# A change to a kernel

A Trainium2 kernel in raw Bass. Each change is traced through the code before it is run; then its result is given, and at the end why.

## The inputs

From the reference program:

~~~python
kernel_name = 'mk_prb_d2_jaxref_r8_95a273'
~~~

The reference program's inputs, by name, type and shape:

~~~text
L0_attn_x: float32 [2, 1024, 256]
L0_attn_W_rvk: float32 [768, 256]
L0_attn_W_out: float32 [256, 256]
L0_attn_time_decay: float32 [256]
L0_attn_time_first: float32 [256]
L0_ffn_Wr: float32 [256, 4]
L0_ffn_br: float32 [4]
L0_ffn_Wg: float32 [4, 256, 1024]
L0_ffn_Wu: float32 [4, 256, 1024]
L0_ffn_Wd: float32 [4, 1024, 256]
L1_attn_block_values: float32 [128, 64, 64, 16]
L1_attn_cols: int32 [128]
L1_attn_rows: int32 [128]
L1_ffn_weight: float32 [256, 256]
L1_ffn_rram_variation: float32 [256, 256]
~~~

## The kernel

This version passes the check below. Parts that the changes do not touch are left out, as marked.

~~~python
from contextlib import ExitStack
import numpy as np
import concourse.bass as bass
from concourse import mybir
F32 = mybir.dt.float32
I32 = mybir.dt.int32
F32R = mybir.dt.float32r
ALU = mybir.AluOpType
ACT = mybir.ActivationFunctionType
AX = mybir.AxisListType
ds = bass.ds
P = 128
BATCH, SEQ, C = 2, 1024, 256
NT = BATCH * SEQ // P
KC = C // P
NE, FF = 4, 1024
# ... lines 17 to 19 left out
QT = 512
ROUNDS = BATCH * SEQ // QT
NBLK, BS, KS = 128, 64, 16
NROW = SEQ // BS
TAPS = KS // 2
XW = C + KS
MACROS = 8
BW = KS * BS // 2
MW = 2 * BW
TRASH = MACROS * TAPS * 2
RING = 4
TH_X, TH_W, SC_W = 0.33, 0.2, 0.6
EPS = 1e-5
# ... lines 33 to 35 left out
RP = 6
# ... lines 37 to 39 left out
def build(nc, x, w_rvk, w_out, decay, first, w_r, b_r, w_g, w_u, w_d, blocks, cols, rows, w_t, rram, out):
# ... lines 41 to 44 left out
    with ExitStack() as ctx:
        place = {}
        def sb(name, shape, dt=F32):
            place[name] = -(-nc.sbuf_base // 32) * 32
            return ctx.enter_context(nc.sbuf_tensor(name, shape, dt))
# ... lines 50 to 53 left out
        def sem(name):
            return ctx.enter_context(nc.semaphore(name))
# ... lines 56 to 73 left out
        acc_cols = MACROS * MW
        acc = sb("acc", [P, acc_cols + MW])
        x_in = big[:, 0:NT * C].rearrange("p (i c) -> p i c", i=NT)
        xn = big[:, per_e:per_e + NT * C].rearrange("p (i c) -> p i c", i=NT)
        acc_runs = acc[:, :].rearrange("p (g o) -> p g o", o=BS)
        acc_taps = acc[:, 0:acc_cols].rearrange("p (g j w) -> p g j w", g=MACROS, j=TAPS)
        ring = sb("ring", [P, RING, BW])
        wk = big[:, NE * per_e:]
        opq = wk[:, per_r:per_r + STATE * (QT + 1)].rearrange("p (a t) -> p a t", a=STATE)
        o0 = per_r + STATE * (QT + 1)
        b1, b2 = (wk[:, o0 + n * QT:o0 + (n + 1) * QT] for n in range(2))
        b3 = opq[:, 1, 1:QT + 1]
# ... lines 86 to 99 left out
        wrvk_sb = big[:, w_at:w_at + KC * 3 * C].rearrange("p (k c) -> p k c", k=KC)
        wr_sb = sb("wr_sb", [P, KC, NE])
        br_sb = sb("br_sb", [P, NE])
        dec = sb("dec", [P, KC])
        wv = sb("wv", [P, KC])
        uv = sb("uv", [P, KC])
        carry = sb("carry", [P, KC, ROUNDS + 2, STATE])
        hs = sb("hs", [P, 2, KC])
        cab = sb("cab", [P, 2, KC])
        ident = sb("ident", [P, P])
        ident_r = sb("ident_r", [P, P], F32R)
        before = th[:, 0, 0:P]
        after = h[:, 0:P]
        zero = h[:, P:P + C]
        iota = h_t[:, 0, :]
        iota_r = h_t[:, 1, :]
        ones = th[:, 0, P:2 * P]
        fold = sb("fold", [P, NE])
        starts = sb("starts", [P, NT])
        tiles = sb("tiles", [P, LOADS])
        rows_i = sb("rows_i", [P, NBLK], I32)
        cols_i = sb("cols_i", [P, NBLK], I32)
        rc_i = sb("rc_i", [P, 2], I32)
        slot_i = sb("slot_i", [P, NBLK], I32)
        spill = sb("spill", [P, NBLK])
        lower = sb("lower", [P, 1])
        rp_i = sb("rp_i", [P, 1], I32)
        srow_i = sb("srow_i", [P, MACROS], I32)
        scol_i = sb("scol_i", [P, MACROS], I32)
        pairs_i = sb("pairs_i", [P, 1], I32)
        pos_i = sb("pos_i", [P, NT], I32)
        eid_i = sb("eid_i", [P, LOADS], I32)
        used_i = sb("used_i", [P, 1], I32)
        top_w = sb("top_w", [P, NT])
# ... lines 134 to 139 stand in the diff
        xqt_r = over("xqt_r", "tr", 0, NT * C).rearrange("p (k n) -> p k n", k=KC)
        wt_hi = over("wt_hi", "big", NE * per_e + o1 + 512, KC * C).rearrange("p (k c) -> p k c", k=KC)
        wt_lo = over("wt_lo", "th", 512, KC * C).rearrange("p (k c) -> p k c", k=KC)
# ... lines 143 to 145 left out
        w_hi = over("w_hi", "big", e2 + NT * P * KC, KC * 3 * C).rearrange("p (k c) -> p k c", k=KC)
        w_lo = over("w_lo", "big", w_at, KC * 3 * C).rearrange("p (k c) -> p k c", k=KC)
        wr_2 = over("wr_2", "big", e2 + NT * P * KC + KC * 3 * C, KC * 2 * NE).rearrange("p (k e) -> p k e", k=KC)
        assert NT * P * KC + KC * 3 * C + KC * 2 * NE <= per_e
        lg_t = big[0:2 * NE, 3 * per_e:3 * per_e + NT * P]
# ... lines 151 to 167 left out
        odd = key
        same = b2[:, 256:384]
        tmp = b2[:, 384:512]
        first_b = b3[:, 0:128]
        gid_d = b3[:, 128:256]
        row_b = b3[:, 256:384]
        col_b = b3[:, 384:512]
        sel = opq[:, 2, 0:MACROS]
        sm = opq[:, 3, 0:16]
        keyc, seenc, firstc, fidx, gid, rowf, colf = (sm[:, n:n + 1] for n in range(7))
        spare = h[:, :].rearrange("p (j q o) -> p j q o", j=TAPS, q=2)
        pg = [bank("pg0"), bank("pg1")]
        pu = [bank("pu0"), bank("pu1")]
        pt = [bank("pt0"), bank("pt1")]
# ... lines 182 to 191 stand in the diff
        s_wt = sem("s_wt")
        s_k = sem("s_k")
        s_p = sem("s_p")
# ... lines 195 to 201 stand in the diff
        s_wh = sem("s_wh")
        s_wl = sem("s_wl")
        s_lt = sem("s_lt")
        s_lc = sem("s_lc")
# ... lines 206 to 211 left out
        s_fb = sem("s_fb")
        s_gp = sem("s_gp")
        s_gd = sem("s_gd")
        s_gt = sem("s_gt")
        s_cv = sem("s_cv")
        s_sc = sem("s_sc")
        s_bk = [sem(f"s_bk{n}") for n in range(RING)]
        s_ba = sem("s_ba")
# ... lines 220 to 232 left out
        s_re = sem("s_re")
# ... lines 234 to 258 left out
        s_za = sem("s_za")
        s_sd2 = sem("s_sd2")
        s_sp = sem("s_sp")
# ... lines 262 to 272 stand in the diff
            def step(eng, ins):
                ins.then_inc(s, 1)
                count[0] += 1
                eng.wait_ge(s, count[0])
# ... lines 277 to 280 left out
        TAIL = LOOP + ROUND_TILES * (ROUNDS - 1)
# ... lines 282 to 297 left out
            for s_, _, more in pairs_:
                eng.sem_inc(s_, more)
        @block.sync
# ... lines 301 to 310 stand in the diff
            sp.dma_start(slots_y[MAYBE * P:MT * P, :].rearrange("(i p) c -> p i c", p=P),
                         zero.unsqueeze(1).to_broadcast([P, MT - MAYBE, C])).then_inc(s_zf, 16)
            def load_part(e, part_):
# ... lines 314 to 316 left out
                sp.dma_start(to.rearrange("p (k f) -> p k f", k=KF if part_ == 2 else KC),
                             from_.rearrange("(k p) f -> p k f", p=P)).then_inc(s_we[e], 16)
            def expert_here(e):
                sp.wait_ge(s_we[e], 48)
# ... lines 321 to 334 stand in the diff
                with sp.Fori(a_, b_) as i:
                    for n in range(RING):
                        refill(RING * i + n, n)
            expert_here(0)
            refills(1, 2)
            sp.wait_ge(s_rv, RP * ROUNDS)
            turn = 2
            for e in (1, 2):
                for q in range(3):
                    load_part(e, q)
                    refills(turn, turn + 1)
                    turn += 1
                if e == 2:
                    expert_here(1)
            refills(turn, turn + 2)
            expert_here(2)
            refills(turn + 2, E3_TURN)
            sp.wait_ge(s_wk, UNIT * KC * (ROUNDS - 1))
# ... lines 353 to 358 left out
            for n in range(full * RING, NBLK):
                refill(n, n % RING)
            sp.wait_ge(s_cv, 1)
            many = sp.value_load(pairs_i[0:1, 0:1], min_val=0, max_val=NBLK)
            with sp.If(many > MACROS):
                sp.wait_ge(s_ht, 2 * MT)
                with sp.Fori(0, NBLK) as n:
                    sp.wait_ge(s_sp, n + 1)
                    for q in range(2):
                        sp.dma_start(spare[:, :, q, :], blocks[ds(n, 1)].rearrange("a p (j o) -> p (a j) o", j=TAPS))\
                            .then_inc(s_sd2, 16)
            for n in range(NT // 2):
                sp.wait_ge(s_fa, 2 * n + 2)
                sp.dma_start(out_v[:, 2 * n:2 * n + 2, :], x1[:, 2 * n:2 * n + 2, :]).then_inc(s_o, 16)
            sp.wait_ge(s_o, 16 * (NT // 2))
        @block.gpsimd
# ... lines 375 to 380 stand in the diff
            step(g, g.memset(lower[64:128, :], 1.0))
            step(g, g.affine_select(out=ident[:, :], in_=ident[:, :], compare_op=ALU.not_equal, fill=1.0,
                                    base=0, pattern=[[-1, P]], channel_multiplier=1))
            step(g, g.affine_select(out=before[:, :], in_=ones[:, :], compare_op=ALU.is_gt, fill=0.0,
                                    base=0, pattern=[[1, P]], channel_multiplier=-1))
            step(g, g.affine_select(out=after, in_=ones[:, :], compare_op=ALU.is_gt, fill=0.0,
# ... lines 387 to 390 left out
                           allow_small_or_imprecise_dtypes=True))
            step(g, g.iota(starts[:, :], pattern=[[P, NT]], base=0, channel_multiplier=0,
                           allow_small_or_imprecise_dtypes=True))
# ... lines 394 to 419 stand in the diff
                add_block(n, n % RING, n // RING + 1)
            g.wait_ge(s_y, MT)
            for n in range(2):
                g.wait_ge(s_ys[n], 16 * ((MT + 1 - n) // 2 + 1))
            for i in range(NT):
                if i == 4:
                    g.memset(xc[:, :, :, 0:KS], 0.0).then_inc(s_zz, 1)
                g.indirect_dma_start(out=yg[:, i, :], out_offset=None, in_=slots_y,
                                     in_offset=bass.IndirectOffsetOnAxis(ap=pos_i[:, i:i + 1], axis=0))\
# ... lines 429 to 467 stand in the diff
                a.wait_ge(s_rv, RP * j + p + 1)
                dst = (kvr_loop[:, j - 1] if j else kvr0[:, 0])[:, c, kind, :]
                if kind == 2:
                    a.activation(dst, src[:, :], ACT.Tanh, scale=0.5).then_inc(s_re, 1)
                else:
                    a.activation(dst, src[:, :], ACT.Copy).then_inc(s_re, 1)
            def exps(n, c):
                a.wait_ge(s_wk, UNIT * n + 3)
                a.activation(b2, b1, ACT.Relu).then_inc(s_ex, 1)
                a.activation(b3, b1, ACT.Relu, scale=-1.0).then_inc(s_ex, 1)
                a.wait_ge(s_ex, EXPS * n + 1)
                a.activation(opq[:, 4, 1:QT + 1], b2, ACT.Exp, scale=-1.0).then_inc(s_ex, 1)
                a.wait_ge(s_ex, EXPS * n + 2)
                a.activation(b3, b3, ACT.Exp, scale=-1.0).then_inc(s_ex, 1)
                a.activation(b1, b2, ACT.Exp, scale=-1.0, bias=hs[:, 1, c:c + 1]).then_inc(s_ex, 1)
            def scaled(n, c):
                a.wait_ge(s_wk, UNIT * n + 4)
                a.wait_ge(s_ex, EXPS * n + 5)
                a.activation(b2, opq[:, 3, 1:QT + 1], ACT.Copy, scale=cab[:, 1, c:c + 1]).then_inc(s_ex, 1)
            def load_slot_tile(s):
                a.dma_start(xs[:, :], slots_x[ds(s * P, P), :]).then_inc(s_xs, 16)
            def slot_tile_out(s, par):
                a.wait_ge(s_xt, s + 1)
                a.activation(xs_t[:, par, :, :], pr[:, 0:KC * P].rearrange("p (k n) -> p k n", k=KC), ACT.Copy)\
                    .then_inc(s_xe, 1)
                load_slot_tile(s + 1)
            def half_t(s, f):
                a.wait_ge(s_tr, 2 * s + f + 1)
                a.activation(h_t[:, 4 * f:4 * f + 4, :], pt[f][:, :].rearrange("p (k n) -> p k n", k=4), ACT.Copy)\
                    .then_inc(s_ht, 1)
            def tanh(s, f):
                a.wait_ge(s_gu, 2 * s + f + 1)
                a.activation(th[:, f, :], pg[f][:, :], ACT.Tanh, scale=0.5).then_inc(s_th, 1)
            def y_out(s, par, reuse):
                a.wait_ge(s_y, s + 1)
                a.wait_ge(s_ys[par], reuse + 16)
                a.activation(y_sb[:, par, :], py[:, 0:C], ACT.Copy).then_inc(s_ye, 1)
                a.wait_ge(s_ye, s + 1)
                a.dma_start(slots_y[ds(s * P, P), :], y_sb[:, par, :]).then_inc(s_ys[par], 16)
            def tile(s, par, unit=None, first_tile=False, stored=None):
                tanh(s, 0)
                if not first_tile:
                    half_t(s - 1, 1)
                slot_tile_out(s + 1, 1 - par)
# ... lines 512 to 514 left out
                if not first_tile:
                    y_out(s - 1, 1 - par, stored)
                half_t(s, 0)
                if unit:
# ... lines 519 to 525 stand in the diff
                if q == EXPS_AT[0]:
                    a.wait_ge(s_hs, 2)
                    a.activation(cab[:, :, :], hs[:, :, :], ACT.Exp).then_inc(s_cab, 1)
# ... lines 529 to 541 stand in the diff
                with a.Fori(0, ROUNDS - 1) as it:
                    for jj in range(ROUND_TILES):
                        u = (it * 2 + (2 + jj // 2), jj // 2) if jj % 2 == 0 else None
                        tile(it * ROUND_TILES + (LOOP + jj), (LOOP + jj) % 2, unit(u),
                             stored=(it * 2 + (LOOP + jj - 1) // 2) * 16)
                for s in range(TAIL, MAYBE):
                    if s == LATE_LOADS:
                        a.wait_ge(s_wk, UNIT * 2 * ROUNDS)
# ... lines 550 to 557 left out
            with a.If(e9 > NE - 2):
                with a.Fori(1, ROUNDS) as j:
# ... lines 560 to 575 left out
            a.activation(ve[:, 0:1], ve[:, 0:1], ACT.Sqrt).then_inc(s_q0, 1)
            def root(m):
                a.wait_ge(s_v1, m + 1)
                a.activation(ve[:, 4 * m:4 * m + 4], ve[:, 4 * m:4 * m + 4], ACT.Sqrt).then_inc(s_q1, 1)
            def normalise(i):
                b, r = i // 8, 2 * (i % 8)
                a.activation(xc[64:128, b, r + 1, KS - 2:KS - 2 + C], x1[64:128, i, :], ACT.Identity,
                             bias=nmr[64:128, i:i + 1], scale=rstd[64:128, i:i + 1]).then_inc(s_lo, 1)
            def shift(i):
                b, r = i // 8, 2 * (i % 8)
                a.wait_ge(s_lo, i + 1)
                a.activation(xc[0:64, b, r + 1, KS - 1:KS - 1 + C], xc[64:128, b, r + 1, KS - 2:KS - 2 + C], ACT.Copy)\
                    .then_inc(s_xca, 1)
                a.wait_ge(s_ln, i + 1)
                a.activation(xc[64:128, b, r, KS - 2:KS - 2 + C], xc[0:64, b, r, KS - 1:KS - 1 + C], ACT.Copy)\
# ... lines 591 to 599 left out
            for i in range(NT):
                a.wait_ge(s_qt, i + 1)
                a.activation(xqt_r[:, :, col_of(i):col_of(i) + P],
                             four[i % 2][:, 0:KC * P].rearrange("p (k n) -> p k n", k=KC), ACT.Copy).then_inc(s_qe, 1)
        @block.tensor
# ... lines 605 to 611 stand in the diff
                        mm = t.transpose(eight[n][:, q:q + P], xn[:, 2 * n + tt, k * P:(k + 1) * P], ident[:, :])
                mm.then_inc(s_tp, 1)
            def piece(j, p, dst):
                c, kind = p // 3, p % 3
                w0 = (2 - kind) * C + c * P
                parts = [(w, src, k) for k in range(KC) for w, src in ((w_hi, x_hi), (w_lo, x_hi), (w_hi, x_lo))]
                for n, (w, src, k) in enumerate(parts):
                    mm = t.matmul(dst[:, :], w[:, k, w0:w0 + P], src[:, k, j * QT:(j + 1) * QT],
                                  start=(n == 0), stop=(n == len(parts) - 1))
# ... lines 621 to 677 stand in the diff
                        mm = t.matmul(dst[:, :], xs_t[:, par, k, :],
                                      big[:, ds(e * per_e + (w_at + k * FF + 512 * f), 512)],
                                      start=(k == 0), stop=(k == KC - 1))
                mm.then_inc(s_gu, 1)
            def turn_h(s, f):
                t.wait_ge(s_h, 2 * s + f + 1)
                for k in range(4):
                    q = 4 * f + k
                    mm = t.transpose(pt[f][:, k * P:(k + 1) * P], h[:, q * P:(q + 1) * P], ident[:, :])
                mm.then_inc(s_tr, 1)
            def turn_slots(s):
                t.wait_ge(s_xs, 16 * (s + 1))
                for k in range(KC):
                    mm = t.transpose(pr[:, k * P:(k + 1) * P], xs[:, k * P:(k + 1) * P], ident[:, :])
                mm.then_inc(s_xt, 1)
            def down(s):
# ... lines 694 to 696 left out
                for k in range(KF):
                    mm = t.matmul(py[:, 0:C], h_t[:, k, :], big[:, ds(e * per_e + (down_at + k * C), C)],
                                  start=(k == 0), stop=(k == KF - 1))
                mm.then_inc(s_y, 1)
            def tile(s, par, first_tile=False):
# ... lines 702 to 704 left out
                if not first_tile:
                    t.wait_ge(s_h, 2 * s - 1)
                gate_up(s, par, 0, e)
                if not first_tile:
                    turn_h(s - 1, 1)
# ... lines 710 to 717 stand in the diff
                else:
                    down(s - 1)
                turn_h(s, 0)
# ... lines 721 to 728 stand in the diff
                for jj in range(ROUND_TILES):
                    tile(it * ROUND_TILES + (LOOP + jj), (LOOP + jj) % 2)
# ... lines 731 to 740 left out
            t.wait_ge(s_wk, UNIT * 2 * ROUNDS)
            def attend(i):
                t.matmul(eight[i // 2][:, C * (i % 2):C * (i % 2) + C], ident[:, :], x1[:, i, :],
                         start=True, stop=False)
                for k in range(KC):
                    mm = t.matmul(eight[i // 2][:, C * (i % 2):C * (i % 2) + C], tr[:, k, col_of(i):col_of(i) + P], wout_sb[:, k, :],
                                  start=False, stop=(k == KC - 1))
                mm.then_inc(s_at, 1)
# ... lines 749 to 754 left out
            def dense(i):
# ... lines 756 to 758 left out
                dst = four[2 + i % 2][:, 0:C]
                parts = [(k, w) for k in range(KC) for w in (wt_hi, wt_lo)]
                for n, (k, w) in enumerate(parts):
                    mm = t.matmul(dst, xqt_r[:, k, col_of(i):col_of(i) + P],
# ... lines 763 to 769 stand in the diff
                t.wait_ge(s_lo, (b + 1) * NT // 2)
                for s in range(MACROS):
                    t.wait_ge(s_a1, NT // 2 if s < MACROS // 2 else NT)
                    if b:
                        t.wait_ge(s_za, s + 1)
                    c = t.value_load(scol_i[0:1, s:s + 1], min_val=0, max_val=NROW - 1)
                    for j in range(TAPS):
                        mm = t.matmul(eight[s][:, 0:C], acc_taps[:, s, j, :],
                                      xc[:, b, ds(c, 1), 2 * j:2 * j + C].rearrange("p a u -> p (a u)"),
                                      start=(j == 0), stop=(j == TAPS - 1))
                    mm.then_inc(s_z1, 1)
            many = t.value_load(pairs_i[0:1, 0:1], min_val=0, max_val=NBLK)
            with t.If(many > MACROS):
                t.wait_ge(s_za, 2 * MACROS)
                t.sem_inc(s_sp, 1)
                with t.Fori(0, NBLK) as n:
                    c = t.value_load(cols_i[0:1, ds(n, 1)], min_val=0, max_val=NROW - 1)
                    t.wait_ge(s_sd2, n * 32 + 32)
                    t.wait_ge(s_sv, n + 1)
                    for j in range(TAPS):
                        mm = t.matmul(pt[0][:, :].rearrange("p (b u) -> p b u", b=BATCH),
                                      spare[:, j, :, :].rearrange("p q o -> p (q o)"),
                                      xc[:, :, ds(c, 1), 2 * j:2 * j + C].rearrange("p b a u -> p b (a u)"),
                                      start=(j == 0), stop=(j == TAPS - 1))
                    mm.then_inc(s_sp, 1)
            t.wait_ge(s_w1, 1)
            t.wait_ge(s_za, MACROS + 4)
            for i in range(NT):
# ... lines 798 to 800 left out
                for k in range(KC):
                    mm = t.matmul(four[i % 2][:, k * P:(k + 1) * P], xq_r[:, i, k * P:(k + 1) * P],
                                  ident_r[:, :], start=True, stop=True)
                mm.then_inc(s_qt, 1)
# ... lines 805 to 808 left out
        def _(v):
            step = stepper(s_p)
            def moments(m):
                own = range(4 * m, 4 * m + 4)
                v.wait_ge(s_x[m], 16)
                for i in own:
                    ins = v.bn_stats(stats[:, i, :], x_in[:, i, :])
# ... lines 816 to 830 stand in the diff
                v.tensor_tensor(x_lo[:, :, own].rearrange("p k (t n) -> p k t n", t=2),
# ... lines 832 to 851 stand in the diff
            step(v, v.scalar_tensor_tensor(out=key, in0=slot_i[:, :], scalar=float(NROW), in1=cols_i[:, :],
                                           op0=ALU.mult, op1=ALU.add))
            step(v, v.scalar_tensor_tensor(out=keyc, in0=rp_i[:, :], scalar=float(NROW), in1=rc_i[:, 1:2],
                                           op0=ALU.mult, op1=ALU.add))
            step(v, v.tensor_copy(rowf, rp_i[:, :]))
            step(v, v.tensor_copy(colf, rc_i[:, 1:2]))
            step(v, v.tensor_scalar(same, key, keyc, None, ALU.is_equal))
            step(v, v.scalar_tensor_tensor(out=odd, in0=slot_i[:, :], scalar=-2.0, in1=rows_i[:, :],
                                           op0=ALU.mult, op1=ALU.add))
            step(v, v.tensor_copy(rows_i[:, :], slot_i[:, :]))
            step(v, v.tensor_tensor(tmp, same, after, ALU.mult))
            step(v, v.tensor_reduce(seenc, tmp, AX.X, ALU.add))
            step(v, v.tensor_scalar(firstc, seenc, 0.0, None, ALU.is_equal))
            v.tensor_scalar(first_b, ones[:, :], firstc, None, ALU.mult).then_inc(s_fb, 1)
            step(v, v.tensor_tensor(tmp, same, iota_r, ALU.mult))
            step(v, v.tensor_reduce(fidx, tmp, AX.X, ALU.max))
# ... lines 868 to 874 stand in the diff
            step(v, v.tensor_scalar(col_b, ones[:, :], colf, None, ALU.mult))
            v.tensor_scalar(sel, iota[:, 0:MACROS], gid, firstc, ALU.is_equal, ALU.mult).then_inc(s_gd, 1)
            v.wait_ge(s_lg, 1)
            step(v, v.tensor_tensor(lg, pr[:, 0:64].rearrange("p (i e) -> p i e", e=NE),
                                    br_sb[:, :].unsqueeze(1).to_broadcast([P, NT, NE]), ALU.add))
            step(v, v.tensor_reduce(mx, lg, AX.X, ALU.max))
            v.tensor_tensor(lg, lg, mx.unsqueeze(2).to_broadcast([P, NT, NE]), ALU.subtract).then_inc(s_sub, 1)
            v.wait_ge(s_sub, 1)
            step(v, v.tensor_scalar(eq, lg, 0.0, None, ALU.is_ge))
            step(v, v.tensor_copy(oh[:, :, 0], eq[:, :, 0]))
            step(v, v.tensor_copy(seen, eq[:, :, 0]))
            for e in range(1, NE):
                ins = v.tensor_tensor(oh[:, :, e], eq[:, :, e], seen, ALU.is_gt)
                if e < NE - 1:
# ... lines 889 to 903 stand in the diff
                ins = v.tensor_tensor_scan(incl[:, e, :], ones[:, 0:NT], total[:, e, :], 0.0, ALU.mult, ALU.add)
            step(v, ins)
            step(v, v.tensor_tensor(cmp, incl[:, :, NT - 1:NT].to_broadcast([P, NE, NT]),
                                    starts[:, :].unsqueeze(1).to_broadcast([P, NE, NT]), ALU.is_gt))
            step(v, v.tensor_reduce(t_e, cmp, AX.X, ALU.add))
            step(v, v.tensor_tensor_scan(t_end, ones[:, 0:NE], t_e, 0.0, ALU.mult, ALU.add))
            step(v, v.tensor_tensor(t_beg, t_end, t_e, ALU.subtract))
            step(v, v.tensor_tensor(ps, incl.rearrange("p e i -> p i e"), pr[:, 64:128].rearrange(
                "p (i e) -> p i e", e=NE), ALU.add))
            step(v, v.tensor_tensor(ps, ps, pr[:, 128:192].rearrange("p (i e) -> p i e", e=NE), ALU.subtract))
            step(v, v.tensor_scalar(t_beg, t_beg, float(P), None, ALU.mult))
            step(v, v.tensor_tensor(ps, ps, t_beg.unsqueeze(1).to_broadcast([P, NT, NE]), ALU.add))
            step(v, v.tensor_tensor(ps, ps, oh, ALU.mult))
            step(v, v.tensor_reduce(pos, ps, AX.X, ALU.add))
            step(v, v.tensor_copy(pos_i[:, :], pos))
            step(v, v.tensor_copy(used_i[:, :], t_end[:, NE - 1:NE]))
            step(v, v.tensor_tensor(ecmp, tiles[:, :].unsqueeze(2).to_broadcast([P, LOADS, 3]),
# ... lines 921 to 926 stand in the diff
            step(v, v.tensor_copy(ident_r[:, :], ident[:, :]))
            step(v, v.memset(carry[:, :, :, 0:1], -1e38))
            step(v, v.memset(carry[:, :, :, 1:STATE], 0.0))
            v.wait_ge(s_cu, 1)
            step(v, v.tensor_scalar(wv[:, :], wv[:, :], -1.0, None, ALU.mult))
            step(v, v.tensor_tensor(hs[:, 0, :], wv[:, :], uv[:, :], ALU.add))
            v.tensor_scalar(hs[:, 1, :], hs[:, 0, :], 0.0, None, ALU.min).then_inc(s_hs, 1)
            v.wait_ge(s_hs, 1)
            v.tensor_scalar(hs[:, 0, :], hs[:, 0, :], -1.0, 0.0, ALU.mult, ALU.min).then_inc(s_hs, 1)
            def wkv(n, j, c, part_, j_static=False):
# ... lines 937 to 939 left out
                o_old, o_new = opq[:, 0, 0:QT], opq[:, 0, 1:QT + 1]
                ps_new, qs_new = b3, opq[:, 2, 1:QT + 1]
                add_old, add_new = opq[:, 3, 0:QT], opq[:, 3, 1:QT + 1]
                up_old, up_new = opq[:, 4, 0:QT], opq[:, 4, 1:QT + 1]
                w_b = wv[:, c:c + 1].to_broadcast([P, QT])
# ... lines 945 to 948 left out
                pieces = RP * j + 3 * c
                steps = [
                    lambda: v.tensor_copy(opq[:, :, 0:1], carry[:, c, ds(j, 1), :].rearrange("p a q -> p q a")),
                    lambda: scan(o_new, w_b, kk, opq[:, 0, 0:1], ALU.add, ALU.max),
                    lambda: stt(out=b1, in0=o_old, scalar=wv[:, c:c + 1], in1=kk, op0=ALU.add, op1=ALU.subtract),
                    lambda: tt_(add_new, up_new, vv, ALU.mult),
                    lambda: scan(qs_new, up_old, b3, opq[:, 2, 0:1], ALU.add, ALU.mult),
                    lambda: scan(ps_new, add_old, b3, opq[:, 1, 0:1], ALU.add, ALU.mult),
                    lambda: stt(out=b1, in0=qs_new, scalar=ca, in1=b1, op0=ALU.mult, op1=ALU.add),
                    lambda: stt(out=b2, in0=ps_new, scalar=ca, in1=b2, op0=ALU.mult, op1=ALU.add),
                    lambda: v.tensor_copy(carry[:, c, ds(j + 2, 1), :].rearrange("p a q -> p q a"),
                                          opq[:, :, QT:QT + 1]),
                    lambda: v.reciprocal(b1, b1),
                    lambda: stt(out=b2, in0=tt, scalar=1.0, in1=b2, op0=ALU.add, op1=ALU.mult),
                    lambda: stt(out=tr[:, c, ds(j * QT, QT)], in0=b2, scalar=0.5, in1=b1, op0=ALU.mult, op1=ALU.mult),
                ]
                assert len(steps) == UNIT
                waits = {1: [(s_re, pieces + 1)],
                         3: [(s_re, pieces + 2), (s_ex, EXPS * n + 3)],
# ... lines 968 to 970 left out
                         10: [(s_re, pieces + 3)],
                         11: [(s_rv, RP * j + RP)]}
# ... lines 973 to 977 left out
            def act_half(s, f):
                v.wait_ge(s_th, 2 * s + f + 1)
                v.scalar_tensor_tensor(out=th[:, f, :], in0=th[:, f, :], scalar=1.0, in1=pu[f][:, :],
                                       op0=ALU.add, op1=ALU.mult).then_inc(s_ha, 1)
                v.wait_ge(s_ha, 2 * s + f + 1)
                v.scalar_tensor_tensor(out=h[:, 512 * f:512 * f + 512], in0=pg[f][:, :], scalar=0.5,
                                       in1=th[:, f, :], op0=ALU.mult, op1=ALU.mult).then_inc(s_h, 1)
# ... lines 985 to 1023 left out
            v.scalar_tensor_tensor(out=wt_lo, in0=pos_w, scalar=-0.5, in1=wt_hi.bitcast(F32), op0=ALU.mult,
                                   op1=ALU.subtract).then_inc(s_w1, 1)
            v.wait_ge(s_q0, 1)
            def sums_of(m):
# ... lines 1028 to 1030 left out
                for i in own:
                    v.scalar_tensor_tensor(out=x1[:, i, :], in0=yg[:, i, :], scalar=top_w[:, i:i + 1],
                                           in1=eight[i // 2][:, C * (i % 2):C * (i % 2) + C],
                                           op0=ALU.mult, op1=ALU.add).then_inc(s_a1, 1)
                v.wait_ge(s_a1, 4 * m + 4)
                for i in own:
                    ins = v.bn_stats(stats[:, i, :], x1[:, i, :])
                step(v, ins)
                for i in own:
                    ins = v.bn_aggr(mv[:, i, :], stats[:, i, :])
                step(v, ins)
                v.tensor_scalar(ve[:, 4 * m:4 * m + 4], mv[:, 4 * m:4 * m + 4, 1], EPS, None, ALU.add).then_inc(s_v1, 1)
            def normalise(m):
# ... lines 1044 to 1046 left out
                v.scalar_tensor_tensor(out=nmr[:, own], in0=mv[:, own, 0], scalar=-1.0, in1=rstd[:, own],
                                       op0=ALU.mult, op1=ALU.mult).then_inc(s_nm, 1)
                for i in range(4 * m, 4 * m + 4):
                    b, r = i // 8, 2 * (i % 8)
                    v.tensor_scalar(xc[0:64, b, r, KS - 1:KS - 1 + C], x1[0:64, i, :], mv[0:64, i, 0:1],
                                    rstd[0:64, i:i + 1], ALU.subtract, ALU.mult).then_inc(s_ln, 1)
# ... lines 1053 to 1058 left out
            def quantise(b):
                v.wait_ge(s_lo, 8 * b + 8)
                for q in range(2):
                    rows_ = slice(64 * q, 64 * q + 64)
                    src = xc[rows_, b, q:NROW:2, KS - 1 - q:KS - 1 - q + C]
                    dst = xq_r[rows_, 8 * b:8 * b + 8, :]
                    step(v, v.tensor_scalar(dst, src, TH_X, None, ALU.is_gt))
                    v.scalar_tensor_tensor(out=dst, in0=src, scalar=-TH_X, in1=dst.bitcast(F32), op0=ALU.is_lt,
                                           op1=ALU.subtract).then_inc(s_xq, 1)
            quantise(0)
            def conv_sums(b):
                for s in range(MACROS):
                    r = v.value_load(srow_i[0:1, s:s + 1], min_val=0, max_val=NROW // 2 - 1)
                    v.wait_ge(s_z1, b * MACROS + s + 1)
                    if b or s:
                        v.wait_ge(s_za, b * MACROS + s)
                    rows_ = x1_rows[:, b, ds(r, 1), :].rearrange("p a c -> p (a c)")
                    v.tensor_tensor(rows_, rows_, eight[s][:, 0:C], ALU.add).then_inc(s_za, 1)
# ... lines 1077 to 1079 left out
            v.wait_ge(s_za, 2 * MACROS)
            many = v.value_load(pairs_i[0:1, 0:1], min_val=0, max_val=NBLK)
            with v.If(many > MACROS):
# ... lines 1083 to 1091 left out
                v.wait_ge(s_sv, NBLK + 1)
            for i in range(NT):
                v.wait_ge(s_f, i + 1)
                v.tensor_tensor(x1[:, i, :], x1[:, i, :], four[2 + i % 2][:, 0:C], ALU.add).then_inc(s_fa, 1)
# ... lines 1096 to 1127 left out
~~~

## The check

Each version is built for the chip and then run in the instruction-level simulator with its race detector on. The run must end, and the outputs must be finite and agree with the reference within bounds. A version can fail by a data race, a semaphore race, a deadlock, NaN or inf, wrong values, a read of memory that it has not written, or a refusal by the build. The simulator fills memory that was never written with NaN and refuses most reads of bytes that still belong to an earlier tile.

## Change 1, to the kernel above

~~~diff
--- before.py
+++ after.py
@@ -134,6 +134,7 @@
         stats = sb("stats", [P, NT, 6])
         mv = sb("mv", [P, NT, 2])
         ve = sb("ve", [P, NT])
+        eps = sb("eps", [P, 1])
         rstd = sb("rstd", [P, NT])
         nmr = sb("nmr", [P, NT])
         xq_r = over("xq_r", "big", yg_at, NT * C).rearrange("p (i c) -> p i c", i=NT)
@@ -182,10 +183,11 @@
         py = bank("py")
         pr = bank("pr")
         four = [pg[0], pu[0], pg[1], pu[1]]
-        six = four + pt
-        eight = six + [py, pr]
+        seven = pt + [py] + four
+        eight = four + pt + [py, pr]
         s_x = [sem(f"s_x{n}") for n in range(4)]
         s_c = sem("s_c")
+        s_az = sem("s_az")
         s_wr = sem("s_wr")
         s_zf = sem("s_zf")
         s_we = [sem(f"s_we{n}") for n in range(NE)]
@@ -195,7 +197,9 @@
         s_ve = sem("s_ve")
         s_sd = sem("s_sd")
         s_rs = sem("s_rs")
+        s_w2 = sem("s_w2")
         s_xn = sem("s_xn")
+        s_xo = sem("s_xo")
         s_tp = sem("s_tp")
         s_ta = sem("s_ta")
         s_tv = sem("s_tv")
@@ -262,11 +266,10 @@
         s_sv = sem("s_sv")
         s_o = sem("s_o")
         block = ctx.enter_context(nc.Block())
-        N_CONST = 12
+        N_CONST = 13
         E3_TURN = 22
-        EXPS_AT = (15, RP * ROUNDS)
-        SLOTS_AT = 23
-        SOFTMAX_AT = 8
+        EXPS_AT = (10, 19)
+        SOFTMAX_AT = 4
         N_SMALL = 8
         def stepper(s):
             count = [0]
@@ -301,10 +304,17 @@
         def _(sp):
             def load_x(n):
                 sp.dma_start(x_in[:, 4 * n:4 * n + 4, :], x_v[:, 4 * n:4 * n + 4, :]).then_inc(s_x[n], 16)
-            load_x(0)
+            for n in range(4):
+                load_x(n)
             sp.dma_start(wrvk_sb[:, :, :], w_rvk.rearrange("(k p) c -> p k c", p=P)).then_inc(s_wr, 16)
-            for n in range(1, 4):
-                load_x(n)
+            sp.dma_start(wr_sb[:, :, :], w_r.rearrange("(k p) e -> p k e", p=P)).then_inc(s_c, 16)
+            sp.dma_start(br_sb[:, :], b_r.partition_broadcast(P)).then_inc(s_c, 16)
+            sp.dma_start(dec[:, :], decay).then_inc(s_c, 16)
+            sp.dma_start(uv[:, :], first).then_inc(s_c, 16)
+            sp.dma_start(rows_i[:, :], rows.partition_broadcast(P)).then_inc(s_c, 16)
+            sp.dma_start(cols_i[:, :], cols.partition_broadcast(P)).then_inc(s_c, 16)
+            sp.dma_start(rc_i[:, 0:1], rows.unsqueeze(1)).then_inc(s_c, 16)
+            sp.dma_start(rc_i[:, 1:2], cols.unsqueeze(1)).then_inc(s_c, 16)
             sp.wait_ge(s_k, 1)
             sp.dma_start(slots_x.rearrange("(i p) c -> p i c", p=P),
                          zero.unsqueeze(1).to_broadcast([P, LOADS, C])).then_inc(s_zf, 16)
@@ -321,14 +331,17 @@
                 sp.sem_inc(s_wt, 1)
             for n in range(RING):
                 sp.dma_start(ring[:, n, :], blocks[n]).then_inc(s_bk[n], 16)
-            sp.wait_ge(s_xn, NT)
+            sp.dma_start(acc[:, :].rearrange("p (g c) -> p g c", c=C),
+                         zero.unsqueeze(1).to_broadcast([P, (acc_cols + MW) // C, C])).then_inc(s_az, 16)
+            sp.wait_ge(s_xn, NT // 2)
+            sp.wait_ge(s_xo, NT // 2)
             for q in range(3):
                 load_part(0, q)
             sp.wait_ge(s_sc, 16 * NT)
             sp.dma_start(xs[:, :], slots_x[0:P, :]).then_inc(s_xs, 16)
             full = NBLK // RING
             def refill(n, slot):
-                sp.wait_ge(s_ba, n - RING + 2)
+                sp.wait_ge(s_ba, n - RING + 1)
                 sp.dma_start(ring[:, slot, :], blocks[ds(n, 1)].rearrange("a p w -> p (a w)"))\
                     .then_inc(s_bk[slot], 16)
             def refills(a_, b_):
@@ -375,6 +388,7 @@
         def _(g):
             step = stepper(s_k)
             step(g, g.memset(zero, 0.0))
+            step(g, g.memset(eps[:, :], EPS))
             step(g, g.memset(ones[:, :], 1.0))
             step(g, g.memset(ident[:, :], 0.0))
             step(g, g.memset(lower[0:64, :], 0.0))
@@ -394,26 +408,28 @@
             step(g, g.iota(tiles[:, :], pattern=[[1, LOADS]], base=0, channel_multiplier=0,
                            allow_small_or_imprecise_dtypes=True))
             g.wait_ge(s_wh, 1)
-            g.tensor_tensor(w_lo, wrvk_sb[:, :, :], w_hi.bitcast(F32), ALU.subtract).then_inc(s_wl, 1)
-            g.wait_ge(s_wh, 2)
             g.tensor_tensor(wr_2[:, :, NE:], wr_sb[:, :, :], wr_2[:, :, 0:NE].bitcast(F32), ALU.subtract)\
                 .then_inc(s_wl, 1)
-            g.memset(acc[:, :], 0.0).then_inc(s_ba, 1)
             g.wait_ge(s_pos, 1)
-            g.wait_ge(s_xn, NT)
+            g.wait_ge(s_xn, NT // 2)
+            g.wait_ge(s_xo, NT // 2)
             g.wait_ge(s_zf, 32)
             for i in range(NT):
                 g.indirect_dma_start(out=slots_x, out_offset=bass.IndirectOffsetOnAxis(ap=pos_i[:, i:i + 1], axis=0),
                                      in_=xn[:, i, :], in_offset=None).then_inc(s_sc, 16)
             g.wait_ge(s_cv, 1)
-            def add_block(n, place, turn):
+            g.wait_ge(s_az, 16)
+            def add_block(n, place, turn, first_add=False):
                 slot = g.value_load(slot_i[0:1, ds(n, 1)], min_val=0, max_val=TRASH)
                 g.wait_ge(s_bk[place], 16 * turn)
-                g.wait_ge(s_ba, n + 1)
+                if not first_add:
+                    g.wait_ge(s_ba, n)
                 a = acc_runs[:, ds(slot, TAPS, 2), :]
                 g.tensor_tensor(a, a, ring[:, place, :].rearrange("p (j o) -> p j o", j=TAPS), ALU.add)\
                     .then_inc(s_ba, 1)
-            with g.Fori(0, NBLK // RING) as i:
+            for n in range(RING):
+                add_block(n, n, 1, first_add=n == 0)
+            with g.Fori(1, NBLK // RING) as i:
                 for n in range(RING):
                     add_block(RING * i + n, n, i + 1)
             for n in range(NBLK // RING * RING, NBLK):
@@ -429,39 +445,38 @@
                     .then_inc(s_gy[i // 4], 16)
         @block.scalar
         def _(a):
-            a.dma_start(wr_sb[:, :, :], w_r.rearrange("(k p) e -> p k e", p=P)).then_inc(s_c, 16)
-            a.dma_start(br_sb[:, :], b_r.partition_broadcast(P)).then_inc(s_c, 16)
-            a.dma_start(dec[:, :], decay).then_inc(s_c, 16)
-            a.dma_start(uv[:, :], first).then_inc(s_c, 16)
-            a.dma_start(rows_i[:, :], rows.partition_broadcast(P)).then_inc(s_c, 16)
-            a.dma_start(cols_i[:, :], cols.partition_broadcast(P)).then_inc(s_c, 16)
-            a.dma_start(rc_i[:, 0:1], rows.unsqueeze(1)).then_inc(s_c, 16)
-            a.dma_start(rc_i[:, 1:2], cols.unsqueeze(1)).then_inc(s_c, 16)
             def high(n):
                 a.wait_ge(s_tp, n + 1)
                 a.activation(x_hi[:, :, col_of(2 * n):col_of(2 * n) + 2 * P].rearrange("p k (t n) -> p k t n", t=2),
                              eight[n][:, :].rearrange("p (t k n) -> p k t n", t=2, k=KC), ACT.Copy)\
                     .then_inc(s_ta, 1)
-            for m in range(4):
+            def deviation(m):
                 a.wait_ge(s_ve, m + 1)
-                a.activation(ve[:, 4 * m:4 * m + 4], ve[:, 4 * m:4 * m + 4], ACT.Sqrt).then_inc(s_sd, 1)
-                if m == 1:
-                    a.wait_ge(s_wr, 16)
-                    a.activation(w_hi, wrvk_sb[:, :, :], ACT.Copy).then_inc(s_wh, 1)
+                a.activation(ve[:, 4 * m:4 * m + 4], mv[:, 4 * m:4 * m + 4, 1], ACT.Sqrt, bias=eps[:, 0:1])\
+                    .then_inc(s_sd, 1)
+            def normal(m):
                 a.wait_ge(s_rs, m + 1)
                 for i in range(4 * m, 4 * m + 4):
                     a.activation(xn[:, i, :], x_in[:, i, :], ACT.Identity, bias=nmr[:, i:i + 1],
-                                 scale=rstd[:, i:i + 1]).then_inc(s_xn, 1)
-                if m:
-                    high(2 * m - 2)
-                    high(2 * m - 1)
+                                 scale=rstd[:, i:i + 1]).then_inc(s_xo, 1)
+            a.wait_ge(s_k, N_CONST)
+            deviation(0)
+            deviation(1)
+            normal(1)
+            for n in range(4):
+                high(n)
+            deviation(2)
+            deviation(3)
+            normal(3)
             a.wait_ge(s_c, 16 * N_SMALL)
             a.activation(wr_2[:, :, 0:NE], wr_sb[:, :, :], ACT.Copy).then_inc(s_wh, 1)
-            high(6)
-            high(7)
+            a.wait_ge(s_wr, 16)
+            a.activation(w_hi, wrvk_sb[:, :, :], ACT.Copy).then_inc(s_wh, 1)
+            for n in range(4, NT // 2):
+                high(n)
             for g in range(ROUNDS):
                 a.wait_ge(s_lt, g + 1)
-                a.activation(lg_t[:, 512 * g:512 * g + 512], eight[4 + g][0:2 * NE, :], ACT.Copy).then_inc(s_lc, 1)
+                a.activation(lg_t[:, 512 * g:512 * g + 512], four[g][0:2 * NE, :], ACT.Copy).then_inc(s_lc, 1)
             a.activation(wv[:, :], dec[:, :], ACT.Exp).then_inc(s_cu, 1)
             def piece(j, p, src):
                 c, kind = p // 3, p % 3
@@ -519,7 +534,7 @@
                     scaled(*unit)
             for n in range(2):
                 a.sem_inc(s_ys[n], 16)
-            for q in range(RP * ROUNDS + 1):
+            for q in range(RP * ROUNDS):
                 if q == SOFTMAX_AT:
                     a.wait_ge(s_sub, 1)
                     a.activation(ex, lg, ACT.Exp).then_inc(s_el, 1)
@@ -529,13 +544,11 @@
                     exps(0, 0)
                     a.wait_ge(s_cab, 1)
                     scaled(0, 0)
-                if q == SLOTS_AT:
-                    slot_tile_out(0, 0)
                 if q == EXPS_AT[1]:
                     exps(1, 1)
                     scaled(1, 1)
-                if q < RP * ROUNDS:
-                    piece(q // RP, q % RP, six[q % 6])
+                piece(q // RP, q % RP, seven[q % 7])
+            slot_tile_out(0, 0)
             def all_tiles(unit):
                 tile(0, 0, first_tile=True)
                 tile(1, 1, stored=0)
@@ -605,7 +618,8 @@
         def _(t):
             t.wait_ge(s_k, N_CONST)
             def turn_pair(n):
-                t.wait_ge(s_xn, 2 * n + 2)
+                m = n // 2
+                t.wait_ge(s_xo if m % 2 else s_xn, 4 * (m // 2) + 2 * (n % 2) + 2)
                 for tt in range(2):
                     for k in range(KC):
                         q = (tt * KC + k) * P
@@ -621,57 +635,47 @@
                 mm.then_inc(s_rv, 1)
             def pieces(q0, q1):
                 for q in range(q0, q1):
-                    if q >= 6:
-                        t.wait_ge(s_re, q - 5)
-                    elif q >= 4:
-                        t.wait_ge(s_lc, q - 3)
-                    else:
-                        t.wait_ge(s_ta, max(q + 1, 2))
-                        t.wait_ge(s_tv, max(q + 1, 2))
-                    piece(q // RP, q % RP, six[q % 6])
-            for n in range(4):
+                    if q >= 7:
+                        t.wait_ge(s_re, q - 6)
+                    elif q >= 3:
+                        t.wait_ge(s_lc, q - 2)
+                    if q == 6:
+                        t.wait_ge(s_cv, 1)
+                    piece(q // RP, q % RP, seven[q % 7])
+            for n in range(NT // 2):
                 turn_pair(n)
             t.wait_ge(s_wh, 1)
             t.wait_ge(s_wl, 1)
-            pieces(0, 2)
-            turn_pair(4)
-            turn_pair(5)
-            pieces(2, 3)
-            turn_pair(6)
-            turn_pair(7)
-            pieces(3, 4)
-            t.wait_ge(s_wl, 2)
             chunk_of = (0, 2, 1, 3)
             for g in range(ROUNDS):
-                t.wait_ge(s_ta, max(2 * g + 2, 5 + g))
-                t.wait_ge(s_tv, max(2 * g + 2, 5 + g))
+                t.wait_ge(s_ta, 2 * g + 2)
+                t.wait_ge(s_tv, 2 * g + 2)
                 for n, (src, k) in enumerate((src, k) for src in (x_hi, x_lo) for k in range(KC)):
-                    mm = t.matmul(eight[4 + g][0:2 * NE, :], wr_2[:, k, :],
-                                  src[:, k, chunk_of[g] * QT:(chunk_of[g] + 1) * QT],
+                    mm = t.matmul(four[g][0:2 * NE, :], wr_2[:, k, :], src[:, k, chunk_of[g] * QT:(chunk_of[g] + 1) * QT],
                                   start=(n == 0), stop=(n == 2 * KC - 1))
                 mm.then_inc(s_lt, 1)
-            pieces(4, 5)
-            t.wait_ge(s_lc, 3)
-            t.wait_ge(s_fb, 1)
-            t.matmul(py[:, 0:P], first_b, before[:, :], start=True, stop=True).then_inc(s_gp, 1)
-            pieces(5, 6)
+            t.wait_ge(s_wh, 2)
+            t.wait_ge(s_w2, 1)
+            pieces(0, 2)
             t.wait_ge(s_lc, ROUNDS)
             for i in range(NT):
                 mm = t.matmul(pr[:, NE * i:NE * i + NE], lg_t[:, i * P:(i + 1) * P], fold[0:2 * NE, :],
                               start=True, stop=True)
             mm.then_inc(s_lg, 1)
-            pieces(6, 7)
-            t.wait_ge(s_gd, 1)
-            t.matmul(py[:, 0:P], ones[:, :], gid_d, start=True, stop=True)
-            t.matmul(py[:, 128:128 + MACROS], row_b, sel, start=True, stop=True)
-            t.matmul(py[:, 144:144 + MACROS], col_b, sel, start=True, stop=True)
-            t.matmul(py[:, 160:161], first_b, ones[:, 0:1], start=True, stop=True).then_inc(s_gt, 1)
-            pieces(7, 8)
+            t.wait_ge(s_fb, 1)
+            t.matmul(pu[1][:, 0:P], first_b, before[:, :], start=True, stop=True).then_inc(s_gp, 1)
+            pieces(2, 4)
             t.wait_ge(s_oh, 1)
             t.matmul(pr[:, 64:128], before[:, :], oh.rearrange("p i e -> p (i e)"), start=True, stop=True)
             t.matmul(pr[:, 128:192], ones[:, :], oh.rearrange("p i e -> p (i e)"), start=True, stop=True)\
                 .then_inc(s_cn, 1)
-            pieces(8, SLOTS_AT)
+            pieces(4, 6)
+            t.wait_ge(s_gd, 1)
+            t.matmul(pu[1][:, 0:P], ones[:, :], gid_d, start=True, stop=True)
+            t.matmul(pu[1][:, 128:128 + MACROS], row_b, sel, start=True, stop=True)
+            t.matmul(pu[1][:, 144:144 + MACROS], col_b, sel, start=True, stop=True)
+            t.matmul(pu[1][:, 160:161], first_b, ones[:, 0:1], start=True, stop=True).then_inc(s_gt, 1)
+            pieces(6, RP * ROUNDS)
             def gate_up(s, par, f, e):
                 for dst, w_at in ((pg[f], 0), (pu[f], up_at)):
                     for k in range(KC):
@@ -710,8 +714,6 @@
                 turn_slots(s + 1)
                 if not first_tile:
                     t.wait_ge(s_h, 2 * s)
-                if first_tile:
-                    t.wait_ge(s_re, RP * ROUNDS - 2)
                 gate_up(s, par, 1, e)
                 if first_tile:
                     t.wait_ge(s_re, RP * ROUNDS)
@@ -721,8 +723,7 @@
             t.wait_ge(s_pos, 1)
             t.wait_ge(s_cv, 1)
             turn_slots(0)
-            pieces(SLOTS_AT, RP * ROUNDS)
-            t.wait_ge(s_re, RP * ROUNDS - 4)
+            t.wait_ge(s_re, RP * ROUNDS)
             tile(0, 0, first_tile=True)
             tile(1, 1)
             with t.Fori(0, ROUNDS - 1) as it:
@@ -763,7 +764,7 @@
                                   w[:, k, :], start=(n == 0), stop=(n == 2 * KC - 1))
                 mm.then_inc(s_f, 1)
             t.wait_ge(s_zz, 1)
-            t.wait_ge(s_ba, NBLK + 1)
+            t.wait_ge(s_ba, NBLK)
             for b in range(BATCH):
                 t.wait_ge(s_xca, (b + 1) * NT)
                 t.wait_ge(s_ln, (b + 1) * NT // 2)
@@ -816,15 +817,17 @@
                 step(v, ins)
                 for i in own:
                     ins = v.bn_aggr(mv[:, i, :], stats[:, i, :])
-                step(v, ins)
-                v.tensor_scalar(ve[:, 4 * m:4 * m + 4], mv[:, 4 * m:4 * m + 4, 1], EPS, None, ALU.add)\
-                    .then_inc(s_ve, 1)
+                ins.then_inc(s_ve, 1)
             def scales(m):
                 own = slice(4 * m, 4 * m + 4)
                 v.wait_ge(s_sd, m + 1)
                 step(v, v.reciprocal(rstd[:, own], ve[:, own]))
                 v.scalar_tensor_tensor(out=nmr[:, own], in0=mv[:, own, 0], scalar=-1.0, in1=rstd[:, own],
                                        op0=ALU.mult, op1=ALU.mult).then_inc(s_rs, 1)
+            def normal(m):
+                for i in range(4 * m, 4 * m + 4):
+                    v.tensor_scalar(xn[:, i, :], x_in[:, i, :], mv[:, i, 0:1], rstd[:, i:i + 1],
+                                    ALU.subtract, ALU.mult).then_inc(s_xn, 1)
             def low(n):
                 v.wait_ge(s_ta, n + 1)
                 own = slice(col_of(2 * n), col_of(2 * n) + 2 * P)
@@ -832,20 +835,24 @@
                                 eight[n][:, :].rearrange("p (t k n) -> p k t n", t=2, k=KC),
                                 x_hi[:, :, own].bitcast(F32).rearrange("p k (t n) -> p k t n", t=2),
                                 ALU.subtract).then_inc(s_tv, 1)
+            v.wait_ge(s_k, N_CONST)
+            step(v, v.tensor_tensor(fold[:, :], ident[:, 0:NE], ident[:, NE:2 * NE], ALU.add))
             moments(0)
+            moments(1)
             scales(0)
-            moments(1)
             scales(1)
+            normal(0)
             moments(2)
-            scales(2)
             low(0)
             low(1)
             moments(3)
+            scales(2)
             scales(3)
+            normal(2)
             for n in range(2, NT // 2):
                 low(n)
-            v.wait_ge(s_k, N_CONST)
-            step(v, v.tensor_tensor(fold[:, :], ident[:, 0:NE], ident[:, NE:2 * NE], ALU.add))
+            v.wait_ge(s_wh, 2)
+            v.tensor_tensor(w_lo, wrvk_sb[:, :, :], w_hi.bitcast(F32), ALU.subtract).then_inc(s_w2, 1)
             v.wait_ge(s_c, 16 * N_SMALL)
             step(v, v.tensor_scalar(slot_i[:, :], rows_i[:, :], 1, None, ALU.arith_shift_right))
             step(v, v.tensor_scalar(rp_i[:, :], rc_i[:, 0:1], 1, None, ALU.arith_shift_right))
@@ -868,7 +875,7 @@
             step(v, v.tensor_scalar(fidx, fidx, -1.0, float(P), ALU.mult, ALU.add))
             step(v, v.tensor_scalar(same, iota, fidx, None, ALU.is_equal))
             v.wait_ge(s_gp, 1)
-            step(v, v.tensor_tensor(tmp, same, py[:, 0:P], ALU.mult))
+            step(v, v.tensor_tensor(tmp, same, pu[1][:, 0:P], ALU.mult))
             step(v, v.tensor_reduce(gid, tmp, AX.X, ALU.add))
             step(v, v.tensor_scalar(gid_d, ident[:, :], gid, None, ALU.mult))
             step(v, v.tensor_scalar(row_b, ones[:, :], rowf, None, ALU.mult))
@@ -889,15 +896,6 @@
                     step(v, ins)
                     step(v, v.tensor_tensor(seen, seen, eq[:, :, e], ALU.max))
             ins.then_inc(s_oh, 1)
-            v.wait_ge(s_gt, 1)
-            step(v, v.scalar_tensor_tensor(out=tmp, in0=py[:, 0:P], scalar=float(2 * TAPS), in1=odd, op0=ALU.mult, op1=ALU.add))
-            step(v, v.tensor_scalar(slot_i[:, :], tmp, float(TRASH), None, ALU.min))
-            step(v, v.tensor_scalar(tmp, odd, lower[:, 0:1], None, ALU.is_equal))
-            step(v, v.scalar_tensor_tensor(out=spill[:, :], in0=py[:, 0:P], scalar=float(MACROS), in1=tmp,
-                                           op0=ALU.is_ge, op1=ALU.mult))
-            step(v, v.tensor_copy(srow_i[:, :], py[:, 128:128 + MACROS]))
-            step(v, v.tensor_copy(scol_i[:, :], py[:, 144:144 + MACROS]))
-            v.tensor_copy(pairs_i[:, :], py[:, 160:161]).then_inc(s_cv, 1)
             v.wait_ge(s_cn, 1)
             total = pr[:, 128:192].rearrange("p (i e) -> p e i", e=NE)
             for e in range(NE):
@@ -921,6 +919,15 @@
                                     t_end[:, 0:3].unsqueeze(1).to_broadcast([P, LOADS, 3]), ALU.is_ge))
             step(v, v.tensor_reduce(eid, ecmp, AX.X, ALU.add))
             v.tensor_copy(eid_i[:, :], eid).then_inc(s_pos, 1)
+            v.wait_ge(s_gt, 1)
+            step(v, v.scalar_tensor_tensor(out=tmp, in0=pu[1][:, 0:P], scalar=float(2 * TAPS), in1=odd, op0=ALU.mult, op1=ALU.add))
+            step(v, v.tensor_scalar(slot_i[:, :], tmp, float(TRASH), None, ALU.min))
+            step(v, v.tensor_scalar(tmp, odd, lower[:, 0:1], None, ALU.is_equal))
+            step(v, v.scalar_tensor_tensor(out=spill[:, :], in0=pu[1][:, 0:P], scalar=float(MACROS), in1=tmp,
+                                           op0=ALU.is_ge, op1=ALU.mult))
+            step(v, v.tensor_copy(srow_i[:, :], pu[1][:, 128:128 + MACROS]))
+            step(v, v.tensor_copy(scol_i[:, :], pu[1][:, 144:144 + MACROS]))
+            v.tensor_copy(pairs_i[:, :], pu[1][:, 160:161]).then_inc(s_cv, 1)
             v.wait_ge(s_el, 1)
             step(v, v.tensor_reduce(sums, ex, AX.X, ALU.add))
             step(v, v.reciprocal(top_w[:, :], sums))
~~~

### Trace

1. Inventory of the diff.
 - `eps` [P,1] is added; `six` becomes `seven = pt + [py] + four`; semaphores `s_az`, `s_w2`, `s_xo` are added.
 - `N_CONST` goes to 13; `EXPS_AT` and `SOFTMAX_AT` move; `SLOTS_AT` goes.
 - sync: four x loads come first, the small loads move here, a DMA from `zero` clears `acc` (`s_az`), and the refill threshold drops by one.
 - gpsimd: `eps` memset added; `w_lo` and the `acc` memset go; scatter waits on `s_xn` and `s_xo`; adds wait on `s_az` and start `s_ba` at 0.
 - scalar: Sqrt with a bias, half of `xn`, `w_hi` after `wr_2`, logits read from `four`, slot tile 0 after all pieces.
 - tensor: all transposes first, new bank rotation, mask matmuls in `pu[1]`.
 - vector: `fold` first, the other half of `xn`, `w_lo`, and the slot block after the positions.

2. Constants. gpsimd has one more `step`, so `s_k` ends at 13 = `N_CONST`. `zero` is still the first step, so sync's `s_k >= 1` still covers it. `eps` is read after the scalar engine's `wait_ge(s_k, N_CONST)`. `fold` reads `ident` after the same wait on vector. This closes.

3. Normalisation. Can `turn_pair` pass on the other engine's half? For n = 0,1 it waits `s_xn` 2,4; n = 2,3 `s_xo` 2,4; n = 4,5 `s_xn` 6,8; n = 6,7 `s_xo` 6,8. Vector normalises groups 0 and 2, scalar groups 1 and 3, so each count matches its tiles.
 - Sync overwrites `x_in` with expert 0 only after both counts reach 8, and vector's `moments(3)` precedes `normal(2)`.
 - Cycle check: scalar does deviations 0 and 1 after `s_ve` 2, `normal(1)` after `s_rs` 2, then `high(0..3)` after turns 0 to 3, which need vector's `normal(0)`. Vector's `low(1)` needs `s_ta` 2; its `moments(3)` follows and feeds `deviation(3)`. No cycle.
 - `scales` reads `mv` after `s_sd`, which follows `s_ve`, so that same-engine read is ordered.

4. Weight splits. `s_wh` 1 is now `wr_2` and 2 is `w_hi`. gpsimd waits 1 and subtracts into `wr_2`, giving `s_wl` 1. Vector waits 2 and writes `w_lo` over `wrvk_sb` elementwise, giving `s_w2`. Tensor takes `s_wl` 1 before the logits and `s_wh` 2 with `s_w2` 1 before piece 0. All matched.

5. PSUM banks. Logit g goes to `four[g]`, banks 0 to 3, after `s_ta`, `s_tv` >= 2g+2, which exceeds g+1. Group 3 requires 8, so `pt`, `py` and `pr` are free for pieces 0, 1, 2 and the fold matmuls.
 - Pieces 3 to 6 use banks 0 to 3 and wait `s_lc` 1 to 4. Piece 6 uses `pu[1]` and also waits `s_cv`, which follows every vector read of `pu[1]`.
 - Piece 7 returns to `pt0` on `s_re` 1; piece 23 waits 17, the count after piece 16, which has the same bank. Good.
 - The mask matmuls in `pu[1]` follow `s_lc` 4, and the second group follows `s_gd`, after vector's first read.

6. Could the piece order hang? Vector reaches `s_oh` on `s_gp` and `s_lg`, then `s_cn`, then `s_gt`. Tensor issues gp, pieces 2-3, cn, pieces 4-5, gt, then piece 6 waits `s_cv`. Scalar's softmax at q = 4 needs `s_sub`, which precedes `s_oh`. `exps(0,0)` at 10 needs `s_wk` 3, whose piece wait is `s_re` 1; `exps(1,1)` at 19 needs unit 1, whose pieces are 3 to 5. No cycle appears. Aliases of `ex`, `cmp` and `key` stand in left-out lines, so the new overlap of lifetimes cannot be judged there.

7. Accumulator counts. Block 0 waits for no `s_ba`; block n waits n; the last, 127, waits 127; the conv matmuls wait 128. Refill 4 reuses slot 0 after `s_ba >= 1`, when block 0 is added. `Fori(1, 32)` uses turn i+1. The clear covers 9216 = 36 × 256 columns, all of `acc`, and gpsimd waits `s_az` 16 before its first add. The destination side closes.

8. The clear's source: `zero = h[:, P:P + C]`, columns 128 to 383 of `h`. The first later writer is `act_half(0, 0)` on vector, `out=h[:, 512 * f:512 * f + 512]`, covering it. What orders that write after the DMA's read? The one printed wait is gpsimd's `g.wait_ge(s_az, 16)`.
 - Chain back from the write: `s_ha`, `s_th`, `s_gu`, then tensor's `gate_up` on tile 0, which needs `s_re` 24, `s_cv`, `s_pos` and slot tile 0. That tile is loaded after `s_sc` 16·NT.
 - gpsimd issues the scatters before `g.wait_ge(s_cv, 1)` and `g.wait_ge(s_az, 16)`, so `s_sc` carries no knowledge of `s_az`.
 - `s_ba` is raised after `s_az`, but sync reads it first in `refills(1, 2)`, after the `xs` load and after `expert_here(0)`. Scalar, vector and tensor wait on no `s_ba` in the printed lines before tile 0.

9. Do the older DMAs from `zero` show the same gap? No: both raise `s_zf`, and gpsimd waits 32 before scattering, so those reads are ordered through `s_sc` and `s_xs`.

10. Does the queue order help? The `acc` clear is issued on the sync queue before expert 0's loads and the `xs` load, whose semaphores are waited on. The Trainium skill's DMA page says completion is not FIFO per issuing engine, and the completion semaphore is the ordering an author has. Its strongly ordered increment gives some physical cover when both transfers spread over the same 16 engines, and the clear has long finished in time. An ordering by semaphore is still absent, and the race detector looks for that.

11. Weighing. Counts, banks and waits of the reordered front part close. The remaining defect is the unordered read of `h` by the clearing DMA against the first SwiGLU write. It does not depend on input values. It would escape only if the detector credits queue order or a left-out line waits on `s_az`. The forecast is a data race on `h`.

Verdict before the run: it fails with a data race (chance of passing: 40 in 100).

### Result

The version passed the check.

## Why change 1 passed

A near version failed with a data race:

~~~text
RaceCondition: Single-core race (core 0)
READ(fold) without proper synchronization with prior op WRITE(fold) which is DVE instruction #58, but this READ is only synchronized with DVE instructions through #57.
Prior Instruction I-5503 : DVE TensorTensor wait:S[s_k]>=13 out=[dt.float32@fold_set:[[4, 128], [1, 4]]] in=[dt.float32@ident_set:[[128, 128], [1, 4]], dt.float32@ident_set+4:[[128, 128], [1, 4]]] op=AluOpType.add  update:S[s_p]++1
[cut]
~~~

From that version to this one:

~~~diff
--- before.py
+++ after.py
@@ -836,4 +836,6 @@
                                 x_hi[:, :, own].bitcast(F32).rearrange("p k (t n) -> p k t n", t=2),
                                 ALU.subtract).then_inc(s_tv, 1)
+            v.wait_ge(s_k, N_CONST)
+            step(v, v.tensor_tensor(fold[:, :], ident[:, 0:NE], ident[:, NE:2 * NE], ALU.add))
             moments(0)
             moments(1)
@@ -852,6 +854,4 @@
             v.wait_ge(s_wh, 2)
             v.tensor_tensor(w_lo, wrvk_sb[:, :, :], w_hi.bitcast(F32), ALU.subtract).then_inc(s_w2, 1)
-            v.wait_ge(s_k, N_CONST)
-            step(v, v.tensor_tensor(fold[:, :], ident[:, 0:NE], ident[:, NE:2 * NE], ALU.add))
             v.wait_ge(s_c, 16 * N_SMALL)
             step(v, v.tensor_scalar(slot_i[:, :], rows_i[:, :], 1, None, ALU.arith_shift_right))
~~~

`fold` is where the near version broke. Before the change, tensor issued `t.wait_ge(s_fb, 1)` ahead of the matmuls reading `fold[0:2 * NE, :]`, and vector raises `s_fb` after writing `fold`. The change puts that wait behind those matmuls, so another wait must cover the write.

Here vector writes `fold` before `moments(0)`, and `step` makes vector wait for its completion. Every later vector increment therefore comes after the write. Tensor meets one in `turn_pair(0)`: `s_xn` at 2, raised by `normal(0)`. The logits' `s_tv` waits and `t.wait_ge(s_w2, 1)` follow before the `fold` matmuls.

The near version wrote `fold` after the `w_lo` subtraction that raises `s_w2`. Tensor's last vector wait before those matmuls was `s_w2`. The message prints the write as DVE instruction #58 and says that the read is synchronized only through #57. In the near version the vector instruction just before that write is the `w_lo` subtraction, so #57 is that one. The printed part of the message names no reader, but the matmuls with `fold[0:2 * NE, :]` are the only reads of `fold` in the printed code. The `s_lc` wait covers scalar's `lg_t` copies, and their chain carried no later vector instruction.

The deciding rule comes from the message: a read must be synchronized with its producing instruction, and the one before it does not suffice.

The trace in hindsight. Steps 10 and 11 made the forecast wrong. Step 8 recounted correctly that no printed `s_az` wait links the clear's read of `zero` to the write of `h`. Step 10 then said of an ordering by semaphore that "the race detector looks for that", without support, and step 11 assumed that a read without that link would be reported. The run reported none; it does not show whether the detector credits DMA order or a left-out line supplies a wait.

Step 10 understated the DMA page. The clear and the later `xs` load both span 128 partitions, so by that page's rule k is 16. An increment lands only after every earlier write from its SDMA engine, and tensor's `s_xs` wait needs all 16. That supports the order on the chip (not run), although the page still advises waiting on the first DMA's own semaphore. "Has long finished in time" had no support.

Step 2 checked only that `fold` "reads `ident` after the same wait". No step followed `fold` to its reader, though the printed move of `t.wait_ge(s_fb, 1)` past those matmuls raised that question.

To carry over. When a reordering moves a wait behind a matmul, list every operand that the wait used to cover, a small constant such as `fold` included, and find a wait still ahead of the read whose increment follows that operand's write.
